# PSUM bank assignment and waits for the last two head groups' shifted scores, and the hand-over of those banks to the second feed-forward

A Trainium2 kernel in raw Bass, reviewed for correctness before it was run.

## The reference

~~~python
import numpy as np
import jax
import jax.numpy as jnp
def _softmax(x, axis=-1):
    return jax.nn.softmax(x, axis=axis)
def _gelu(x):
    return jax.nn.gelu(x, approximate=True)
def _silu(x):
    return jax.nn.silu(x)
def _sigmoid(x):
    return jax.nn.sigmoid(x)
def _layernorm(x, axis=-1, eps=1e-05):
    m = jnp.mean(x, axis=axis, keepdims=True)
    v = jnp.var(x, axis=axis, keepdims=True)
    return (x - m) / jnp.sqrt(v + eps)
def _scatter_add(tgt, idx, src, axis=0):
    return tgt.at[idx].add(src)
def _segment_sum(src, seg, n):
    return jax.ops.segment_sum(src, seg, n)
kernel_name = 'mk_macaron_d1_jaxref_r8_fc11b5'
def setup_inputs(seed: int=0):
    np.random.seed(seed)
    _w = jnp.asarray
    def _L0_attn_setup():
        import math
        import jax, jax.numpy as jnp
        import numpy as np
        EMBED_DIM = 128
        NUM_HEADS = 16
        HEAD_DIM = EMBED_DIM // NUM_HEADS
        def _xavier(key, fan_in, fan_out):
            lim = math.sqrt(6.0 / (fan_in + fan_out))
            return jax.random.uniform(key, (fan_out, fan_in), jnp.float32, -lim, lim)
        key = jax.random.key(seed)
        kx, kq, kk, kv, ko = jax.random.split(key, 5)
        B, L = (4, 256)
        x = jax.random.normal(kx, (B, L, EMBED_DIM), jnp.float32)
        return {'x': x, 'wq': _xavier(kq, EMBED_DIM, EMBED_DIM), 'bq': jnp.zeros((EMBED_DIM,), jnp.float32), 'wk': _xavier(kk, EMBED_DIM, EMBED_DIM), 'bk': jnp.zeros((EMBED_DIM,), jnp.float32), 'wv': _xavier(kv, EMBED_DIM, EMBED_DIM), 'bv': jnp.zeros((EMBED_DIM,), jnp.float32), 'wo': _xavier(ko, EMBED_DIM, EMBED_DIM), 'bo': jnp.zeros((EMBED_DIM,), jnp.float32)}
    _L0_attn_in = _L0_attn_setup()
    def _L0_ffn_setup():
        import jax, jax.numpy as jnp
        import numpy as np
        EMB = 128
        FF = 4 * EMB
        def _ternary(w):
            scale = jnp.maximum(jnp.mean(jnp.abs(w)), 1e-08)
            w_t = jnp.clip(jnp.round(w / scale), -1.0, 1.0)
            return w + jax.lax.stop_gradient(w_t - w)
        key = jax.random.key(seed)
        kx, k1, k2, kb1, kb2 = jax.random.split(key, 5)
        x = jax.random.normal(kx, (4, 256, EMB), dtype=jnp.float32)
        lim1 = 1.0 / np.sqrt(EMB)
        lim2 = 1.0 / np.sqrt(FF)
        W1 = jax.random.uniform(k1, (FF, EMB), jnp.float32, -lim1, lim1)
        b1 = jax.random.uniform(kb1, (FF,), jnp.float32, -lim1, lim1)
        W2 = jax.random.uniform(k2, (EMB, FF), jnp.float32, -lim2, lim2)
        b2 = jax.random.uniform(kb2, (EMB,), jnp.float32, -lim2, lim2)
        return {'x': x, 'W1': W1, 'b1': b1, 'W2': W2, 'b2': b2}
    _L0_ffn_in = _L0_ffn_setup()
    _d = {'L0_attn_x': _L0_attn_in['x'], 'L0_attn_wq': _L0_attn_in['wq'], 'L0_attn_bq': _L0_attn_in['bq'], 'L0_attn_wk': _L0_attn_in['wk'], 'L0_attn_bk': _L0_attn_in['bk'], 'L0_attn_wv': _L0_attn_in['wv'], 'L0_attn_bv': _L0_attn_in['bv'], 'L0_attn_wo': _L0_attn_in['wo'], 'L0_attn_bo': _L0_attn_in['bo'], 'L0_ffn_W1': _L0_ffn_in['W1'], 'L0_ffn_b1': _L0_ffn_in['b1'], 'L0_ffn_W2': _L0_ffn_in['W2'], 'L0_ffn_b2': _L0_ffn_in['b2']}
    _x0 = _d['L0_attn_x']
    _d['L0_attn_x'] = jax.random.normal(jax.random.fold_in(jax.random.key(seed), 1), (16, 512, 128), dtype=_x0.dtype)
    del _x0
    return _d
def reference(L0_attn_x, L0_attn_wq, L0_attn_bq, L0_attn_wk, L0_attn_bk, L0_attn_wv, L0_attn_bv, L0_attn_wo, L0_attn_bo, L0_ffn_W1, L0_ffn_b1, L0_ffn_W2, L0_ffn_b2):
    def _L0_attn_ref(x, wq, bq, wk, bk, wv, bv, wo, bo):
        import math
        import jax, jax.numpy as jnp
        import numpy as np
        EMBED_DIM = 128
        NUM_HEADS = 16
        HEAD_DIM = EMBED_DIM // NUM_HEADS
        def _xavier(key, fan_in, fan_out):
            lim = math.sqrt(6.0 / (fan_in + fan_out))
            return jax.random.uniform(key, (fan_out, fan_in), jnp.float32, -lim, lim)
        B, L, D = x.shape
        H, Dh = (NUM_HEADS, HEAD_DIM)
        def proj(w, b):
            return (jnp.einsum('bld,ed->ble', x, w) + b).reshape(B, L, H, Dh).transpose(0, 2, 1, 3)
        q, k, v = (proj(wq, bq), proj(wk, bk), proj(wv, bv))
        scale = 1.0 / math.sqrt(H)
        scores = jnp.einsum('bhqd,bhkd->bhqk', q, k) * scale
        attn = jax.nn.softmax(scores, axis=-1)
        out = jnp.einsum('bhqk,bhkd->bhqd', attn, v)
        out = out.transpose(0, 2, 1, 3).reshape(B, L, D)
        return jnp.einsum('bld,ed->ble', out, wo) + bo
    def _L0_ffn_ref(x, W1, b1, W2, b2):
        import jax, jax.numpy as jnp
        import numpy as np
        EMB = 128
        FF = 4 * EMB
        def _ternary(w):
            scale = jnp.maximum(jnp.mean(jnp.abs(w)), 1e-08)
            w_t = jnp.clip(jnp.round(w / scale), -1.0, 1.0)
            return w + jax.lax.stop_gradient(w_t - w)
        h = jnp.einsum('bsd,fd->bsf', x, _ternary(W1)) + b1
        h = jax.nn.gelu(h, approximate=False)
        out = jnp.einsum('bsf,df->bsd', h, _ternary(W2)) + b2
        return out
    x = L0_attn_x
    x = x + 0.5 * _L0_ffn_ref(_layernorm(x, axis=-1), L0_ffn_W1, L0_ffn_b1, L0_ffn_W2, L0_ffn_b2)
    x = x + _L0_attn_ref(_layernorm(x, axis=-1), L0_attn_wq, L0_attn_bq, L0_attn_wk, L0_attn_bk, L0_attn_wv, L0_attn_bv, L0_attn_wo, L0_attn_bo)
    x = x + 0.5 * _L0_ffn_ref(_layernorm(x, axis=-1), L0_ffn_W1, L0_ffn_b1, L0_ffn_W2, L0_ffn_b2)
    return x
_drawn_inputs = setup_inputs
def setup_inputs(seed=0):
    import zlib
    import numpy as np
    out = dict(_drawn_inputs(seed))
    spreads = {'L0_attn_bq': (0.0, 0.8),
     'L0_attn_bk': (0.0, 2.0),
     'L0_attn_bv': (0.0, 0.8),
     'L0_attn_bo': (0.0, 2.0)}
    factors = {'L0_attn_wq': 8.0,
     'L0_attn_wk': 8.0,
     'L0_attn_wv': 8.0,
     'L0_attn_wo': 8.0,
     'L0_ffn_b1': 8.0,
     'L0_ffn_b2': 64.0}
    for name, (base, spread) in spreads.items():
        noise = np.random.default_rng([zlib.crc32(name.encode()), seed]).standard_normal(out[name].shape)
        drawn = base * np.exp(spread * noise) if base else spread * noise
        out[name] = jnp.asarray(drawn.astype(out[name].dtype))
    for name, factor in factors.items():
        out[name] = (out[name] * factor).astype(out[name].dtype)
    return out
~~~

## The kernel before

This version passed the check below.

Parts that the change does not touch are left out, as marked.

~~~python
from contextlib import ExitStack
import concourse.bass as bass
from concourse import mybir
F32 = mybir.dt.float32
F32R = mybir.dt.float32r
ALU = mybir.AluOpType
ACT = mybir.ActivationFunctionType
AX = mybir.AxisListType
P = 128
EPS = 1e-5
HEADS = 16
GROUP = 4
HPG = GROUP // 2
BANK_OF = ((0, 1, 2, 1), (0, 2, 1, 2))
BANK_AGO = (4, 3, 3, 2)
ST_ORDER, S_ORDER = (0, 2, 1, 3), (1, 3, 0, 2)
def wait(engine, semaphore, value):
    if not isinstance(value, int) or value > 0:
        engine.wait_ge(semaphore, value)
def build(nc, x, w1, b1, w2, b2, wq, wk, wv, wo, bq, bk, bv, bo, out):
    B, L, D = x.shape
    F = w1.shape[1]
    TILES = L // P
    FT = F // P
    DH = D // HEADS
    NG = HEADS // GROUP
    STEPS = NG * TILES
    SCALE = 1.0 / HEADS ** 0.5
    VW = 32
    ROWS = 4 * DH
    MROW = ROWS
    with ExitStack() as ctx:
        def sb(name, shape, dt=F32):
            return ctx.enter_context(nc.sbuf_tensor(name, shape, dt))
        def sem(name):
            return ctx.enter_context(nc.semaphore(name))
        bank = [ctx.enter_context(nc.psum_tensor(f"bank{k}", [P, 512], F32)) for k in range(8)]
        s_bank, st_bank, o_bank, misc = bank[0:3], bank[3:6], bank[6], bank[7]
        f_t, f_h, f_o = bank[0], bank[1:5], bank[5]
        q_stack = nc.dram_tensor("q_stack", [B, HEADS, 4, DH, L], F32).ap()
        k_stack = nc.dram_tensor("k_stack", [B, HEADS, 4, DH, L], F32).ap()
        m_stack = nc.dram_tensor("m_stack", [B * NG, 2, 2 * HPG * TILES, P], F32).ap()
# ... lines 43 to 49 left out
        w1_t = sb("w1_t", [P, F], F32R)
        w2_t = sb("w2_t", [P, FT, D])
        wq_s, wk_s, wv_s, wo_s = (sb(n, [P, D]) for n in ("wq_s", "wk_s", "wv_s", "wo_s"))
        b1_c = sb("b1_c", [P, FT])
        b2_r, b2_half, bv_r, bo_r = (sb(n, [P, D]) for n in ("b2_r", "b2_half", "bv_r", "bo_r"))
        bq_c, bq_scaled, bk_c = (sb(n, [P, 1]) for n in ("bq_c", "bq_scaled", "bk_c"))
# ... lines 56 to 68 left out
        x_lo = sb("x_lo", [P, 2, L], F32R)
        h = sb("h", [P, 2, FT, L])
        x_t = sb("x_t", [P, L])
        q_full = sb("q_full", [P, L])
# ... lines 73 to 113 left out
        m_in = [sem(f"m_in{c}") for c in range(NG)]
        st_ps, exp_done, pv_done = sem("st_ps"), sem("exp_done"), sem("pv_done")
        o_ready, ot_ps, inv_ready, attn_ready = sem("o_ready"), sem("ot_ps"), sem("inv_ready"), sem("attn_ready")
        at_ps, at_ready, op_ps = sem("at_ps"), sem("at_ready"), sem("op_ps")
# ... lines 118 to 155 left out
        def parts_of(t):
            if not isinstance(t, int):
                return True, True, True, True, True
            return t < B, 1 <= t <= B, t >= 2, t + 1 < B, t + 2 < B
        def ffn_middle(e, step, in_third=None):
            step(2, 0)
            if in_third:
                step(3, 1, None, in_third)
            else:
                step(3, 1)
            with e.Fori(4, B - 8, 2) as t:
# ... lines 167 to 171 left out
        def ffn_tensor(e, s):
            def step(t, slot, before_unit=None, after_unit=None):
# ... lines 174 to 180 left out
                if hidden:
                    e.wait_ge(s.lo_ready, t)
                    for f in range(FT):
                        wait(e, s.h_ready, (t - 2) * FT + f + 1)
                        e.matmul(f_h[f][:, :], w1_t[:, f * P:(f + 1) * P], x_hi[:, 1 - slot, :],
                                 start=True, stop=False)
# ... lines 187 to 190 left out
                if output:
                    e.wait_ge(s.h_ready, (t - 1) * FT)
                    wait(e, s.done, t - 2)
                    for j in range(TILES):
                        if before_unit:
                            before_unit(FT + j)
                        for f in range(FT):
                            i = e.matmul(f_o[:, j * D:(j + 1) * D], h[:, slot, f, j * P:(j + 1) * P],
                                         w2_t[:, f, :], start=(f == 0), stop=(f == FT - 1))
                        if j == TILES - 1:
                            i.then_inc(s.o_ps, 1)
                        if after_unit:
                            after_unit(FT + j)
            return step
        def ffn_scalar(e, s):
            def step(t, slot, between=None):
                transpose, hidden, _, _, _ = parts_of(t)
                if transpose:
                    e.wait_ge(s.t_ps, t + 1)
                    wait(e, s.h_ps, (t - 1) * FT)
                    e.activation(x_hi[:, slot, :], f_t[:, :], ACT.Copy).then_inc(s.hi_ready, 1)
                if between:
                    between()
                if hidden:
                    wait(e, s.o_ps, t - 2)
                    for f in range(FT):
                        e.wait_ge(s.h_ps, (t - 1) * FT + f + 1)
                        e.activation(h[:, 1 - slot, f, :], f_h[f][:, :], ACT.Gelu, bias=b1_c[:, f:f + 1])\
                            .then_inc(s.h_ready, 1)
            return step
        def ffn_vector(e, s, before):
            def first_stats(t):
                ln_stats(e, t, lambda: before(t, t), s)
                ln_aggregate(e, t, t, s)
                ln_add_eps(e, t, t, s)
            def low(t, slot):
                e.wait_ge(s.hi_ready, t + 1)
                wait(e, s.h_ps, (t - 1) * FT)
                e.tensor_tensor(x_lo[:, slot, :], f_t[:, :], x_hi[:, slot, :], ALU.subtract)\
                    .then_inc(s.lo_ready, 1)
            def step(t, slot, after_low=None, before_output=None, low_first=False):
                transpose, _, output, norm, stats = parts_of(t)
                if low_first:
                    low(t, slot)
                if norm:
                    normalise(e, t + 1, 1 - slot, s, s.t_ps)
                if stats:
                    ln_stats(e, t + 2, lambda: before(t + 2, slot), s)
                    if not isinstance(t, int):
                        ln_stats_done(e, t + 2, s)
                if transpose and not low_first:
                    low(t, slot)
                    if after_low:
                        after_low()
                if stats:
                    ln_aggregate(e, t + 2, slot, s)
                    ln_add_eps(e, t + 2, slot, s)
                if before_output:
                    before_output()
                if output:
                    e.wait_ge(s.o_ps, t - 1)
                    e.wait_ge(s.biased, t - 1)
                    r = res[:, t - 2, :, :].rearrange("p j d -> p (j d)")
                    e.scalar_tensor_tensor(r, f_o[:, :], 0.5, r, ALU.mult, ALU.add).then_inc(s.done, 1)
            return step, first_stats
        def add_row(e, t, row, xn_done, signal):
            e.wait_ge(xn_done, t + 1)
            e.tensor_tensor(res[:, t, :, :], res[:, t, :, :],
                            row[:, :].unsqueeze(1).broadcast_to([P, TILES, D]), ALU.add).then_inc(signal, 1)
        def ffn_gpsimd(e, s):
            def step(t, slot):
                if parts_of(t)[-1]:
                    ln_rstd(e, t + 2, slot, s)
                add_row(e, t, b2_half, s.xn_ready, s.biased)
            return step
        V_STEP, AT_STEP, OP_STEP, X_STEP, Q_STEP, K_STEP = 2, 3, 6, 10, 11, 14
        def attention_batches(e, batch, in_last=None):
            batch(0, 0)
            with e.Fori(1, B - 3, 2) as b:
                batch(b, 1)
                batch(b + 1, 0)
            for b in range(B - 3, B - 1):
                batch(b, b % 2)
            if in_last:
                batch(B - 1, (B - 1) % 2, in_last)
            else:
                batch(B - 1, (B - 1) % 2)
        def neighbours(b):
            if not isinstance(b, int):
                return True, True, True
            return b > 0, b + 1 < B, b + 2 < B
        EARLY_AT = {B - 4: (3, 5, 7), B - 3: (1, 4, 5, 7), B - 2: (1, 4, 5, 7), B - 1: (1, 3, 4, 6, 7)}
        EARLY_FIRST = {B - 4: 0, B - 3: 3, B - 2: 7, B - 1: 11, B: 16, B + 1: 24}
        def shifted_bank(kt, i, ahead):
            return st_bank[BANK_OF[kt % 2][i]] if ahead else bank[2 + i]
        def early_bank(n):
            return o_bank if n < 16 or n % 2 else f_t
        def att_tensor(e):
            def half(i):
                return 64 * (i % 2), i // 2
            def transposed_x(b):
                e.wait_ge(att.xn_ready, b + 1)
                for j in range(TILES):
                    m = e.transpose(misc[:, j * P:(j + 1) * P], att_norm.xn[:, 0, j, :], ident[:, :])
                m.then_inc(xt_ps, 1)
            def project_q(b):
                e.wait_ge(xt_ready, b + 1)
                e.matmul(misc[:, :], wq_s[:, :], x_t[:, :], start=True, stop=True).then_inc(q_ps, 1)
            def project_k(b):
                e.matmul(misc[:, :], wk_s[:, :], x_t[:, :], start=True, stop=True).then_inc(k_ps, 1)
            def project_v(b):
                for j in range(TILES):
                    m = e.matmul(misc[:, j * D:(j + 1) * D], x_t[:, j * P:(j + 1) * P], wv_s[:, :],
                                 start=True, stop=True)
                m.then_inc(v_ps, 1)
            def early_score(n):
                g, kt, i = n // 16, n // 4 % 4, n % 4
                if g == 0:
                    wait(e, s_used, n)
                elif n > 16:
                    e.wait_ge(s_used, n - 1)
                else:
                    e.wait_ge(ffn[0].lo_ready, B)
                p, hh = half(S_ORDER[i])
                e.matmul(early_bank(n)[:, :], q_rows[p:p + 64, g, hh, kt * P:(kt + 1) * P],
                         k_rows[p:p + 64, g, hh, :], start=True, stop=True).then_inc(s_ps, 1)
            def score(g, c, kt, i):
                n = 16 * g + 4 * kt + i
                if i > 0:
                    wait(e, s_used, n + 1 - BANK_AGO[i])
                p, hh = half(S_ORDER[i])
                e.matmul(s_bank[BANK_OF[kt % 2][i]][:, :], q_rows[p:p + 64, c, hh, kt * P:(kt + 1) * P],
                         k_rows[p:p + 64, c, hh, :], start=True, stop=True).then_inc(s_ps, 1)
            def shifted(g, c, kt, i, ahead):
                n = 16 * g + 4 * kt + i
                if not ahead:
                    e.wait_ge(exp_done, n + 1 - GROUP)
                elif i in (1, 3):
                    wait(e, exp_done, n + 1 - BANK_AGO[i])
                p, hh = half(ST_ORDER[i])
                e.matmul(shifted_bank(kt, i, ahead)[:, :], k_rows[p:p + 64, c, hh, kt * P:(kt + 1) * P],
                         q_rows[p:p + 64, c, hh, :], start=True, stop=True).then_inc(st_ps, 1)
            def weighted(g, c, kt, vslot):
                if kt == 0:
                    wait(e, o_ready, g)
                e.wait_ge(exp_done, 16 * g + 4 * kt + 4)
                for i in range(GROUP):
                    m = e.matmul(o_bank[VW * i:VW * i + VW, :], v_aug[:, vslot, kt, GROUP * c + i, :],
                                 probs[:, kt % 2, i, :], start=(kt == 0), stop=(kt == TILES - 1))
                m.then_inc(pv_done, 1)
            def transposed_max(g, slot):
                e.wait_ge(s_used, 16 * g + 16)
                e.transpose(misc[0:4 * TILES, 0:P],
                            row_max[:, slot, :, :, :].rearrange("p a b j -> p (a b j)"), ident[:, :])\
                    .then_inc(mt_ps, 1)
            def transposed_o(g, slot):
                e.wait_ge(o_ready, g + 1)
                for j in range(TILES):
                    m = e.transpose(misc[:, j * P:(j + 1) * P], o_sb[:, slot, j * P:(j + 1) * P], ident[:, :])
                m.then_inc(ot_ps, 1)
            def transposed_attn(b):
                e.wait_ge(attn_ready, NG * b + NG)
                for j in range(TILES):
                    m = e.transpose(misc[:, j * P:(j + 1) * P], attn[:, j, :], ident[:, :])
                m.then_inc(at_ps, 1)
# ... lines 356 to 358 left out
                    m = e.matmul(misc[:, j * D:(j + 1) * D], attn_t[:, j * P:(j + 1) * P], wo_s[:, :],
                                 start=True, stop=True)
                m.then_inc(op_ps, 1)
            def small_work(b, s):
                before, after, after2 = neighbours(b)
                c, kt = s // TILES, s % TILES
                g = NG * b + c
                if kt == 0 and (c + 1 < NG or after):
                    if s == 0:
                        if after:
                            e.wait_ge(k_ready, b + 2)
                        else:
                            e.wait_ge(attn_ready, NG * b - 1)
                    elif s == 4:
                        if before:
                            e.wait_ge(at_ready, b)
                        else:
                            e.wait_ge(v_ready, b + 2)
                    elif s == 8:
                        if before:
                            e.wait_ge(att_done, b)
                        else:
                            e.wait_ge(attn_ready, NG * b + 1)
                    elif after2:
                        e.wait_ge(q_ready, b + 3)
                    else:
                        e.wait_ge(attn_ready, NG * b + 2)
                    e.wait_ge(ml_ready, g + 1)
                    transposed_max(g + 1, (c + 1) % 2)
                elif kt == 1 and (c > 0 or before):
                    if c + 1 < NG or after:
                        e.wait_ge(ml_ready, g + 2)
                    else:
                        e.wait_ge(attn_ready, g - 1)
                    transposed_o(g - 1, (c - 1) % 2)
                elif s == V_STEP and after:
                    if before:
                        e.wait_ge(attn_ready, NG * b)
                    else:
                        e.wait_ge(ml_ready, g + 2)
                    project_v(b + 1)
                elif s == AT_STEP and before:
                    if after:
                        e.wait_ge(v_ready, b + 2)
                    transposed_attn(b - 1)
                elif s == OP_STEP and before:
                    e.wait_ge(attn_ready, NG * b + 1)
                    project_out(b - 1)
                elif s == X_STEP and after2:
                    e.wait_ge(attn_ready, NG * b + 2)
                    transposed_x(b + 2)
                elif s == Q_STEP and after2:
                    project_q(b + 2)
                elif s == K_STEP and after2:
                    e.wait_ge(attn_ready, NG * b + 3)
                    project_k(b + 2)
            def batch(b, slot, in_last=None):
                before, after, _ = neighbours(b)
                for s in range(STEPS):
                    c, kt = s // TILES, s % TILES
                    g = NG * b + c
                    ahead = c + 2 < NG or after
                    cs = (c + 2) % NG
                    if kt == 0:
                        e.wait_ge(m_in[c], 32 * (b + 1))
                        if ahead:
                            e.wait_ge(rows_in[cs], 96 * (b + 1 + (c + 2) // NG))
                    for i in range(GROUP):
                        if not before and s == 0 and i == 2:
                            e.wait_ge(ffn[0].done, B)
                        if not ahead and s == STEPS - 2 * TILES and i == 0:
                            e.wait_ge(s_used, 16 * NG * B)
                        shifted(g, c, kt, i, ahead)
                        if not before and s == 0 and i == 0:
                            e.wait_ge(s_used, 2 * 16 - 1)
                        if ahead:
                            score(g + 2, cs, kt, i)
                        if i == (1 if ahead else 2):
                            if s > 0:
                                weighted(NG * b + (s - 1) // TILES, (s - 1) // TILES, (s - 1) % TILES, slot)
                            elif before:
                                weighted(g - 1, NG - 1, TILES - 1, 1 - slot)
                    small_work(b, s)
                    if in_last:
                        in_last(s)
            def begin(step, next_step):
                def next_phase(s):
                    if s == 13:
                        next_step(0, 0)
                def last_units(u):
                    if u == 0:
                        e.wait_ge(rows_in[1], 96)
                    early_score(16 + u)
                    if u == 0:
                        e.wait_ge(k_ready, 2)
                        transposed_max(0, 0)
                def two_before(u):
                    early_score(16 + 2 * u)
                    early_score(17 + 2 * u)
                for t in range(B - 8, B):
                    def after_unit(u):
                        if u == 2:
                            if t == B - 8:
                                transposed_x(0)
                            elif t == B - 7:
                                e.wait_ge(q_ready, 1)
                                project_k(0)
                            elif t == B - 3:
                                e.wait_ge(v_ready, 1)
                                transposed_x(1)
                            elif t == B - 2:
                                e.wait_ge(q_ready, 2)
                                project_k(1)
                        elif u == 7:
                            if t == B - 8:
                                project_q(0)
                            elif t == B - 7:
                                e.wait_ge(k_ready, 1)
                                project_v(0)
                            elif t == B - 3:
                                project_q(1)
                        if t in EARLY_AT and u in EARLY_AT[t]:
                            if t == B - 4 and u == EARLY_AT[t][0]:
                                e.wait_ge(rows_in[0], 96)
                            early_score(EARLY_FIRST[t] + EARLY_AT[t].index(u))
                    step(t, t % 2, None, after_unit)
                step(B, 0, None, last_units)
                step(B + 1, 1, two_before)
                attention_batches(e, batch, next_phase)
            last = NG * B - 1
            def end(step):
                def banks_read(u):
                    if u + 1 < FT:
                        e.wait_ge(exp_done, 16 * last + 13 + u)
                def attention_turned(u):
                    if u == 3:
                        transposed_attn(B - 1)
                step(1, 1, None, banks_read)
                weighted(last, NG - 1, TILES - 1, 1)
                step(2, 0)
                e.wait_ge(attn_ready, last)
                transposed_o(last, 1)
                step(3, 1, None, attention_turned)
                project_out(B - 1)
            return begin, end
        def att_scalar(e):
            def x_transposed(b):
                e.wait_ge(xt_ps, b + 1)
                wait(e, v_ps, b)
                e.activation(x_t[:, :], misc[:, :], ACT.Copy).then_inc(xt_ready, 1)
            def q_out(b):
                e.wait_ge(q_ps, b + 1)
                wait(e, ql_ready, b)
                e.activation(q_full[:, :], misc[:, :], ACT.Identity, bias=bq_scaled[:, :], scale=SCALE)\
                    .then_inc(q_ready, 1)
            def k_out(b):
                e.wait_ge(k_ps, b + 1)
                wait(e, kl_ready, b)
                e.activation(k_full[:, :], misc[:, :], ACT.Identity, bias=bk_c[:, :]).then_inc(k_ready, 1)
            def max_high(g, slot):
                e.wait_ge(mt_ps, g + 1)
                wait(e, m_written, 16 * (g - 1))
                e.activation(m_parts[:, slot, 0, :], misc[0:4 * TILES, 0:P], ACT.Copy, scale=-1.0)\
                    .then_inc(mh_ready, 1)
            def o_out(g, slot):
                e.wait_ge(pv_done, TILES * (g + 1))
                wait(e, ot_ps, g - 1)
                e.activation(o_sb[:, slot, :], o_bank[:, :], ACT.Copy).then_inc(o_ready, 1)
            def attn_out(b):
                e.wait_ge(at_ps, b + 1)
                wait(e, op_ps, b)
                e.activation(attn_t[:, :], misc[:, :], ACT.Copy).then_inc(at_ready, 1)
            def batch(b, slot, in_last=None):
                before, after, after2 = neighbours(b)
                for s in range(STEPS):
                    c, kt = s // TILES, s % TILES
                    g = NG * b + c
                    ahead = c + 2 < NG or after
                    wait(e, pv_done, STEPS * b + s - 1)
                    for i in range(GROUP):
                        n = 16 * g + 4 * kt + i
                        e.wait_ge(st_ps, n + 1)
                        e.activation(probs[:, kt % 2, ST_ORDER[i], :], shifted_bank(kt, i, ahead)[:, :], ACT.Exp)\
                            .then_inc(exp_done, 1)
                        if in_last and i == 1:
                            in_last(s)
                        if kt == 0 and i == 2 and (c > 0 or before):
                            o_out(g - 1, (c - 1) % 2)
                    if kt == 0:
                        if c + 1 < NG or after:
                            max_high(g + 1, (c + 1) % 2)
                    if s == AT_STEP and before:
                        attn_out(b - 1)
                    if after2:
                        if s == X_STEP:
                            x_transposed(b + 2)
                        elif s == Q_STEP:
                            q_out(b + 2)
                        elif s == K_STEP:
                            k_out(b + 2)
            def begin(step, next_step):
                def next_phase(s):
                    if s == 14:
                        next_step(0, 0)
                for t in range(B - 8, B + 1):
                    def between():
                        if t == B - 7:
                            q_out(0)
                        elif t == B - 2:
                            q_out(1)
                        elif t == B:
                            max_high(0, 0)
                    step(t, t % 2, between)
                    if t == B - 8:
                        x_transposed(0)
                    elif t == B - 7:
                        k_out(0)
                    elif t == B - 3:
                        x_transposed(1)
                    elif t == B - 2:
                        k_out(1)
                attention_batches(e, batch, next_phase)
            def end(step):
                step(1, 1)
                o_out(NG * B - 1, 1)
                step(2, 0)
                step(3, 1)
                attn_out(B - 1)
            return begin, end
        def att_vector(e):
            def split(full, parts, source, signal, b):
                e.wait_ge(source, b + 1)
                wait(e, stack_written, 128 * b)
                e.tensor_copy(parts[:, 0, :], full[:, :]).then_inc(signal, 1)
            def v_out(b, slot):
                e.wait_ge(v_ps, b + 1)
                wait(e, pv_done, STEPS * (b - 1))
                e.tensor_tensor(v_aug[:, slot, :, :, 0:DH],
                                misc[:, :].rearrange("p (j h d) -> p j h d", j=TILES, d=DH),
                                bv_r[:, :].rearrange("p (h d) -> p h d", d=DH).unsqueeze(1)
                                .broadcast_to([P, TILES, HEADS, DH]), ALU.add).then_inc(v_ready, 1)
            def reduce_scores(g, c, kt, i, slot, source=None):
                n = 16 * g + 4 * kt + i
                source = source or s_bank[BANK_OF[kt % 2][i]]
                if kt == 0 and i == 0:
                    wait(e, mt_ps, g - 1)
                e.wait_ge(s_ps, n + 1)
                head = S_ORDER[i]
                e.tensor_reduce(row_max[:, slot, head % 2, head // 2, kt:kt + 1], source[:, :],
                                AX.X, ALU.max).then_inc(s_used, 1)
            def max_low(g, slot):
                e.wait_ge(mh_ready, g + 1)
                e.scalar_tensor_tensor(m_parts[:, slot, 1, :], misc[0:4 * TILES, 0:P], -1.0,
                                       m_parts[:, slot, 0, :], ALU.mult, ALU.subtract).then_inc(ml_ready, 1)
            o_view = misc[:, :].rearrange("p (j i r) -> p j i r", j=TILES, r=VW)
            def o_sums(g, slot):
                e.wait_ge(ot_ps, g + 1)
                e.reciprocal(inv_sum[:, slot, :, :], o_view[:, :, :, DH]).then_inc(inv_ready, 1)
            def o_scaled(b, g, c, slot):
                if c == 0:
                    wait(e, at_ps, b)
# ... lines 620 to 629 left out
            def batch(b, slot, in_last=None):
                before, after, after2 = neighbours(b)
                for s in range(STEPS):
                    c, kt = s // TILES, s % TILES
                    g = NG * b + c
                    ahead = c + 2 < NG or after
                    cs = (c + 2) % NG
                    if in_last:
                        in_last(s)
                    for i in range(GROUP):
                        if s == 6 and i == 1 and after2 and not isinstance(b, int):
                            ln_stats_done(e, b + 2, att)
                        if ahead:
                            reduce_scores(g + 2, cs, kt, i, c % 2)
                        if kt == 1 and i == 0 and (c + 1 < NG or after):
                            max_low(g + 1, (c + 1) % 2)
                        if kt == 1 and i == 3 and (c > 0 or before):
                            o_sums(g - 1, (c - 1) % 2)
                        if kt == 2 and i == 0 and (c > 0 or before):
                            o_scaled(b, g - 1, (c - 1) % NG, (c - 1) % 2)
                        if s == V_STEP + 1 and i == 0 and after:
                            v_out(b + 1, 1 - slot)
                        if s == OP_STEP + 1 and i == 0 and before:
                            residual(b - 1)
                        if after2:
                            if s == 5 and i == 1:
                                ln_stats(e, b + 2, lambda: e.wait_ge(ffn[0].done, b + 3), att)
                            elif s == 6 and i == 1:
                                ln_aggregate(e, b + 2, 0, att)
                            elif s == 6 and i == 3:
                                ln_add_eps(e, b + 2, 0, att)
                            elif s in (8, 9) and i % 2 == 0:
                                j = 2 * (s - 8) + i // 2
                                normalise(e, b + 2, 0, att, xt_ps, range(j, j + 1))
                            elif s == Q_STEP + 1 and i == 0:
                                split(q_full, q_parts, q_ready, qh_ready, b + 2)
                            elif s == K_STEP + 1 and i == 0:
                                split(k_full, k_parts, k_ready, kh_ready, b + 2)
            def stats(b):
                ln_stats(e, b, lambda: e.wait_ge(ffn[0].done, b + 1), att)
                ln_aggregate(e, b, 0, att)
                ln_add_eps(e, b, 0, att)
            def reduce_early(first, last):
                for n in range(first, last):
                    reduce_scores(n // 16, n // 16, n // 4 % 4, n % 4, n // 16, early_bank(n))
            def begin(step, next_step, next_stats):
                normalise(e, 0, 0, att, xt_ps)
                def next_phase(s):
                    if s in (8, 9):
                        next_stats(s - 8)
                    elif s == 10:
                        normalise(e, 0, 0, ffn[1], ffn[1].t_ps)
                    elif s == STEPS - 1:
                        next_step(0, 0)
                for t in range(B - 8, B + 2):
                    n = EARLY_FIRST.get(t)
                    last = n + len(EARLY_AT[t]) - 1 if t in EARLY_AT else None
                    def before_output():
                        if t == B - 8:
# ... lines 689 to 694 left out
                        elif B - 4 <= t < B:
# ... lines 696 to 698 left out
                            elif t == B - 1:
                                split(k_full, k_parts, k_ready, kh_ready, 1)
                            reduce_early(n + 2, last)
                        elif t == B:
                            reduce_early(n, n + 2)
                            max_low(0, 0)
                            reduce_early(n + 2, n + 7)
                        elif t == B + 1:
                            reduce_early(n, n + 8)
                    step(t, t % 2, lambda: reduce_early(n, n + 1) if last else None, before_output)
                    if t == B - 6:
                        normalise(e, 1, 0, att, xt_ps)
                    elif t == B - 7:
                        split(k_full, k_parts, k_ready, kh_ready, 0)
                    elif B - 4 <= t < B:
                        reduce_early(last, last + 1)
                    elif t == B:
                        reduce_early(n + 7, n + 8)
                attention_batches(e, batch, next_phase)
            def end(step):
# ... lines 719 to 723 left out
                residual(B - 1)
            return begin, end, stats
        def att_gpsimd(e):
            def low(full, parts, high_ready, signal, b):
# ... lines 728 to 733 left out
            def begin(step):
# ... lines 735 to 748 left out
                batch(B - 1)
            return begin
        def att_sync(e):
            def store_parts(b):
# ... lines 753 to 780 left out
            def batch(b, slot):
                _, after, after2 = neighbours(b)
                for c in range(NG):
                    if c + 3 < NG or after:
                        load_rows(b + (c + 3) // NG, (c + 3) % NG)
                    if c + 1 < NG or after:
                        load_max(b + (c + 1) // NG, (c + 1) % NG, (c + 1) % 2)
                if after2:
# ... lines 789 to 890 left out
        def _(e):
            def x_loaded(t, slot):
                if isinstance(t, int):
                    e.wait_ge(x_in[slot], 16 * (t // 2 + 1))
                else:
                    e.wait_ge(x_in[slot], 8 * (t - slot) + 16)
            step, first_stats = ffn_vector(e, ffn[0], x_loaded)
# ... lines 898 to 902 left out
            e.wait_ge(sums_ps, 1)
            e.tensor_scalar(w_scale[:, :], bank[7][:, 0:2], 1.0 / (D * F), 1e-8, ALU.mult, ALU.max).then_inc(w_step, 1)
            e.wait_ge(w_step, 1)
            e.tensor_scalar(half_up[:, :], w_scale[:, :], 0.5, None, ALU.mult)
# ... lines 907 to 927 left out
        def _(e):
            e.wait_ge(ident_set, 3)
            e.wait_ge(w_ready, 2)
            e.matmul(bank[7][:, 0:2], ones[:, :], w_sum[:, :], start=True, stop=True).then_inc(sums_ps, 1)
            step = ffn_tensor(e, ffn[0])
            step(0, 0)
# ... lines 934 to 945 left out
def kernel(**inputs):
# ... lines 947 to 949 left out
    def rows(v):
        return np.broadcast_to(v, (P, v.shape[0]))
    def columns(v):
        return v.reshape(-1, P).T
    i = {k.removeprefix("L0_"): np.asarray(v) for k, v in inputs.items()}
    laid = {
# ... lines 956 to 961 left out
    for name, a in laid.items():
        a = np.ascontiguousarray(a)
        arrays[f"in_{name}"] = a
        args.append(nc.dram_tensor(f"in_{name}", a.shape, mybir.dt.from_np(a.dtype), kind="ExternalInput").ap())
    out = nc.dram_tensor("out", laid["x"].shape, F32, kind="ExternalOutput").ap()
    build(nc, *args, out)
    r = run_bass_kernel_spmd(nc, [arrays], core_ids=[0])
    return r.results[0]["out"]
~~~

## The change

In the last two head groups of the last batch no further scores are computed ahead, so the shifted scores spread over four PSUM banks. The change takes the three `st_bank` banks first and the borrowed score bank last. Only the fourth shifted matmul then has to wait for the final row-max reductions, and the first three can start earlier. The wait that protects the banks for the second feed-forward becomes a single wait for the last exponential, and a nested condition on the scalar engine is flattened.

~~~diff
--- before.py
+++ after.py
@@ -281,9 +281,9 @@
             return b > 0, b + 1 < B, b + 2 < B
         EARLY_AT = {B - 4: (3, 5, 7), B - 3: (1, 4, 5, 7), B - 2: (1, 4, 5, 7), B - 1: (1, 3, 4, 6, 7)}
         EARLY_FIRST = {B - 4: 0, B - 3: 3, B - 2: 7, B - 1: 11, B: 16, B + 1: 24}
         def shifted_bank(kt, i, ahead):
-            return st_bank[BANK_OF[kt % 2][i]] if ahead else bank[2 + i]
+            return st_bank[BANK_OF[kt % 2][i]] if ahead else bank[(3, 4, 5, 2)[i]]
         def early_bank(n):
             return o_bank if n < 16 or n % 2 else f_t
         def att_tensor(e):
             def half(i):
@@ -425,9 +425,9 @@
                             e.wait_ge(rows_in[cs], 96 * (b + 1 + (c + 2) // NG))
                     for i in range(GROUP):
                         if not before and s == 0 and i == 2:
                             e.wait_ge(ffn[0].done, B)
-                        if not ahead and s == STEPS - 2 * TILES and i == 0:
+                        if not ahead and s == STEPS - 2 * TILES and i == 3:
                             e.wait_ge(s_used, 16 * NG * B)
                         shifted(g, c, kt, i, ahead)
                         if not before and s == 0 and i == 0:
                             e.wait_ge(s_used, 2 * 16 - 1)
@@ -487,10 +487,10 @@
                 attention_batches(e, batch, next_phase)
             last = NG * B - 1
             def end(step):
                 def banks_read(u):
-                    if u + 1 < FT:
-                        e.wait_ge(exp_done, 16 * last + 13 + u)
+                    if u == 0:
+                        e.wait_ge(exp_done, 16 * last + 16)
                 def attention_turned(u):
                     if u == 3:
                         transposed_attn(B - 1)
                 step(1, 1, None, banks_read)
@@ -543,11 +543,10 @@
                         if in_last and i == 1:
                             in_last(s)
                         if kt == 0 and i == 2 and (c > 0 or before):
                             o_out(g - 1, (c - 1) % 2)
-                    if kt == 0:
-                        if c + 1 < NG or after:
-                            max_high(g + 1, (c + 1) % 2)
+                    if kt == 0 and (c + 1 < NG or after):
+                        max_high(g + 1, (c + 1) % 2)
                     if s == AT_STEP and before:
                         attn_out(b - 1)
                     if after2:
                         if s == X_STEP:
~~~

## The check

The check is the build for the chip, then a run in the instruction-level simulator with its race detector on. The run must end, and the outputs must be finite and agree with the reference within bounds. The ways it can end:

A. it passes
B. a data race: two accesses to the same memory (SBUF, PSUM or DRAM) that nothing orders, a PSUM bank conflict among them
C. a semaphore race: a wait that different increments can meet, or an increment or clear that is not ordered with a wait and can change what the wait sees
D. deadlock or hang: instructions wait on each other for ever, whether the build finds the cycle, the simulator stops, or the run times out
E. NaN or inf turns up in an output or on the way
F. wrong values: finite, but they differ from the reference by more than the check allows
G. a read of memory that was never written or still holds another tile's data, or an access out of bounds
H. the build refuses the kernel: no space, an operand or instruction that the hardware rules do not allow, or a check of the builder such as low-precision accumulation
I. the chip stops the program with an error

## The review, before the run

**Bank map.** `s_bank` is banks 0-2, `st_bank` is banks 3-5, `o_bank` is 6 and `misc` is 7. With `ahead` false (batch B-1, c = 2 and 3), the old `bank[2 + i]` gave banks 2, 3, 4, 5. The new `bank[(3, 4, 5, 2)[i]]` gives 3, 4, 5, 2. Tensor and scalar both call `shifted_bank`, so writer and reader agree on the bank.

**Steady state, s = 9 to 15.** Each i keeps its bank, so the previous user of the bank is exponential n-4. `e.wait_ge(exp_done, n + 1 - GROUP)` covers exactly that one. Safe.

**Transition, s = 8 (c = 2, kt = 0). This is the place that deserves the least trust.** Let G = 16g, so n = G + i. The step before is s = 7, with `ahead` true and kt = 3. It uses `BANK_OF[1] = (0, 2, 1, 2)`:
- exponential G-4 reads bank 3
- exponential G-3 reads bank 5
- exponential G-2 reads bank 4
- exponential G-1 reads bank 5

The new matmuls compare with those as follows.
- i = 0 writes bank 3, last read by G-4. The wait is `exp_done >= G-3`, which means G-4 has finished. Safe.
- i = 1 writes bank 4, last read by G-2, so it needs `exp_done >= G-1`. The wait gives only G-2, one short.
- i = 2 writes bank 5, last read by G-1, so it needs `exp_done >= G`. The wait gives only G-1, one short.
- i = 3 writes bank 2, last read by a row-max reduction. The moved `e.wait_ge(s_used, 16 * NG * B)` covers it. Safe.

The old map matched the wait. Bank 3 came at i = 1, bank 4 at i = 2 (G-2 finished) and bank 5 at i = 3 (G-1 finished).

**Could another wait close the gap?**
- `weighted` for step 7 waits for `exp_done >= G`, but with `ahead` false it is issued at `i == (1 if ahead else 2)`, after `shifted` for i = 2. In ahead steps it comes at i = 1, and that is what protects i = 2 there.
- At s = 7, `weighted` waits only for G-4.
- `small_work` does nothing at s = 7.
- `m_in[2]` follows the max chain (`max_high` at s = 4, `max_low` at s = 5). Its DMA code is not shown, but a load needed before group g has no reason to wait for the end of group g-1. It may delay the matmul, but nothing shown makes it order G-2 or G-1.
- `s_used` counts vector reductions, and none of them shows exponential G-2 or G-1 finished.

TensorE can therefore write bank 4 while ScalarE still reads it for `ACT.Exp`, and likewise bank 5. The PSUM page of the Trainium skill says a TensorE write and a ScalarE access to one bank and quadrant at once is a collision that the hardware does not arbitrate. Here the whole bank on all 128 partitions is shared.

**Feed-forward hand-over.** `f_h` is banks 1-4. Hidden unit 0 uses bank 1, free since `s_used` is complete. `banks_read(0)` then waits for `16 * last + 16`, so every exponential is finished before banks 2, 3 and 4 are written. Safe. The final exponentials need `st_ps` and earlier `pv_done` counts and stand behind `next_step(0, 0)`, which waits for the second feed-forward's `t_ps`; all of these are issued before, so there is no cycle.

**`f_t` (bank 0).** `next_step(0, 0)` runs after s = 13, well after the moved `s_used` wait at s = 8. Safe.

**Moved `s_used` wait.** All scores are issued by s = 7, so the count can be reached. No deadlock.

**Scalar refactor.** `if kt == 0 and (...)` is the same condition as before.

**Shapes, dtypes and numerics** are unchanged. If the race corrupted data, wrong probabilities for batch B-1 would follow, but the race detector should report first.

Chances: A 6%, B 88%, C 1%, D 1%, E 0.5%, F 2%, G 0.5%, H 0.5%, I 0.5%.

Forecast: B

## The result

The version failed with a data race.

~~~text
PsumBankConflict: PSUM bank conflict (core 0): PE WRITE(bank4) and the earlier Activation READ(bank4) both use PSUM bank 4, partitions 0-31, and nothing orders them: the earlier instruction is Activation instruction #1262 and engine PE is only synchronized with Activation instructions through #1261. Two engines may not access one 2048-byte PSUM bank within the same 32-partition quadrant at the same time, reads included and whether or not their bytes overlap (here partitions 0-127 on Activation and 0-127 on PE): the bank is one single-ported RAM per partition and the hardware does not arbitrate. On trn2 the NEFF runs to completion and NRT reports TRAINIUM_NC_ERROR_TYPE_PSUM_COLLISION (NRT_EXEC_COMPLETED_WITH_ERR, code 1004), a colliding read can return corrupted data and a colliding Activation or DVE write is mostly dropped; measured for every pairing of a PE write, an Activation read or write and a DVE read or write in one block, clean across quadrants and across banks. Order the two with a semaphore wait, or put them on different banks. (neuron-cc's scheduler fences such pairs, in a pass concourse does not run; Tile serializes the accesses to each PSUM bank.)
Prior Instruction I-2533 : ACT Activation wait:S[st_ps]>=991 out=[dt.float32@probs_set+2560:[[4096, 128], [1, 512]]] in=[dt.float32@bank4_set:[[512, 128], [1, 512]], 0, 1, 0] func=ActivationFunctionType.Exp  update:S[exp_done]++1
Current Instruction I-8139 :  PE Matmult wait:S[exp_done]>=990 out=[dt.float32@bank4_set:[[512, 128], [1, 512]]] in=[dt.float32r@q_rows_set+2560:[[4096, 64], [1, 512]], dt.float32r@k_rows_set+2560:[[4096, 64], [1, 128]]] start_tensor_calc=True stop_tensor_calc=True tile_size=(64, 128) tile_position=(0, 0)  update:S[st_ps]++1
~~~

## The repair

A later version passed the same check. Against the failing version:

~~~diff
--- before.py
+++ after.py
@@ -318,19 +318,20 @@
                 n = 16 * g + 4 * kt + i
                 if i > 0:
                     wait(e, s_used, n + 1 - BANK_AGO[i])
                 p, hh = half(S_ORDER[i])
                 e.matmul(s_bank[BANK_OF[kt % 2][i]][:, :], q_rows[p:p + 64, c, hh, kt * P:(kt + 1) * P],
                          k_rows[p:p + 64, c, hh, :], start=True, stop=True).then_inc(s_ps, 1)
             def shifted(g, c, kt, i, ahead):
                 n = 16 * g + 4 * kt + i
                 if not ahead:
-                    e.wait_ge(exp_done, n + 1 - GROUP)
+                    ago = max(BANK_AGO[1:]) if (c, kt) == (NG - 2, 0) else GROUP
+                    e.wait_ge(exp_done, n + 1 - ago)
                 elif i in (1, 3):
                     wait(e, exp_done, n + 1 - BANK_AGO[i])
                 p, hh = half(ST_ORDER[i])
                 e.matmul(shifted_bank(kt, i, ahead)[:, :], k_rows[p:p + 64, c, hh, kt * P:(kt + 1) * P],
                          q_rows[p:p + 64, c, hh, :], start=True, stop=True).then_inc(st_ps, 1)
             def weighted(g, c, kt, vslot):
                 if kt == 0:
                     wait(e, o_ready, g)
                 e.wait_ge(exp_done, 16 * g + 4 * kt + 4)
~~~

## Why

**The lines.** The change moved the banks of the non-ahead matmuls with `bank[(3, 4, 5, 2)[i]]`. It left the wait in `shifted` as it was: `e.wait_ge(exp_done, n + 1 - GROUP)`. That wait means "the exponential four places back has finished". It protects a bank only if that exponential, or an earlier one, was the bank's last reader.

**The trip.** There are B = 16 batches of 512 rows and NG = 4, so the last batch is b = 15. Its third group, c = 2, is g = 62, the first group with `ahead` false, and its first index is 16 * 62 = 992. The step before it (c = 1, kt = 3) is still `ahead` and uses `BANK_OF[1] = (0, 2, 1, 2)`:

- index 988 in bank 3
- index 989 in bank 5
- index 990 in bank 4
- index 991 in bank 5

The reader of index 990 raises `exp_done` to 991. In the new step, i = 1 has n = 993 and goes to bank 4. It waits for 993 + 1 - 4 = 990, one short.

**The message.** The PE instruction carries `wait:S[exp_done]>=990` and the Activation instruction `wait:S[st_ps]>=991`, which is index 990. The operand offset agrees: `q_rows_set+2560` is c = 2, hh = 1 (2 * 1024 + 512), the half that `ST_ORDER[1] = 2` selects. The `k_rows` offset is the same, so kt = 0. PE is synchronised with Activation through #1261, and the reader is #1262. That also settles that no other wait, `m_in[2]` included, closed the gap in this run.

By the same arithmetic i = 2 (n = 994) was one short as well. It writes bank 5 after waiting for 991, and the reader of index 991 raises the count to 992. The run stopped before any report on that pair.

The old map fitted the wait at this step. Bank 3 fell on i = 1 (needs 989, got 990), bank 4 on i = 2 (needs 991, got 991) and bank 5 on i = 3 (needs 992, got 992). Bank 2 at i = 0 was guarded by `s_used`.

**The repair.** It keeps the new map and changes only the wait at the transition: `ago = max(BANK_AGO[1:]) if (c, kt) == (NG - 2, 0) else GROUP`. With `BANK_AGO = (4, 3, 3, 2)` that is 3, so the waits become:

- i = 0: 990, needs 989
- i = 1: 991, needs 991
- i = 2: 992, needs 992
- i = 3: 993, which bank 2 does not need

The surplus wait at i = 3 cannot hang. Index 992 has its matmul issued three places earlier, and its exponential also needs `pv_done` of 16 * 15 + 8 - 1 = 247, which the `weighted` call in step 7 supplies. On every later step each i keeps its bank, so `GROUP` is right there.

This cures the fault: the matmul now waits for the instruction that reads its bank. The moved `s_used` wait, the single wait in `banks_read` and the flattened scalar condition stay in the passing version, and they played no part.

**Not settled.** Whether a narrower wait, 3 only for i = 1 and 2, would also pass is not run. Nothing above shows times, so any gain from the new map over the old is unknown.

## On a chip

It could do harm on a chip as well. The Trainium skill's PSUM page measures a TensorE write against a ScalarE read of one bank and quadrant as a collision that ends with status 1004 and mostly gives the reader wrong data, which here would spoil the probabilities of the last batch. Whether the two instructions would really overlap in time in this kernel is not shown; the code only leaves them free to.

## The review in hindsight

The review forecast B and named the very pair that the tool reported. The deciding step was to write out which exponential last read each bank at the change from the `ahead` map to the new one, and to set that against the wait: "i = 1 writes bank 4, last read by G-2, so it needs `exp_done >= G-1`. The wait gives only G-2, one short." With G = 992 these are 991 and 990: the message shows `exp_done>=990` on the PE instruction, and its reader, index 990, is the one that raises the count to 991.

It then looked for another wait that might cover the gap, and found that `weighted` comes only after `shifted` for i = 2 when `ahead` is false. For `m_in[2]`, whose load code is left out, it rightly said that nothing shown makes it an order. The run confirmed that. Its second suspicion, bank 5 at i = 2, follows from the same count and is covered by the repair, though no report names it. The lines it called safe, the moved `s_used` wait, `banks_read` and the scalar condition, are all kept in the passing version.

## What to carry to other kernels

A wait of the form "the use k places back has finished" is tied to the order in which slots are handed out. When a change permutes that order, recompute for each slot which instruction read or wrote it last, above all at the step where one assignment gives way to another. Where every index keeps its slot from step to step, as here from s = 9 on, a permutation looks harmless in steady state; the seam is where the distance can shrink. Count PSUM by whole bank and quadrant, with reads by other engines included.
